# Split-precision F32R output projection in the first block pass, and a shorter lead for the attention schedule

A Trainium2 kernel in raw Bass, reviewed for correctness before it was run.

## The reference

~~~python
import numpy as np
import jax
import jax.numpy as jnp
def _softmax(x, axis=-1):
    return jax.nn.softmax(x, axis=axis)
def _gelu(x):
    return jax.nn.gelu(x, approximate=True)
def _silu(x):
    return jax.nn.silu(x)
def _sigmoid(x):
    return jax.nn.sigmoid(x)
def _layernorm(x, axis=-1, eps=1e-05):
    m = jnp.mean(x, axis=axis, keepdims=True)
    v = jnp.var(x, axis=axis, keepdims=True)
    return (x - m) / jnp.sqrt(v + eps)
def _scatter_add(tgt, idx, src, axis=0):
    return tgt.at[idx].add(src)
def _segment_sum(src, seg, n):
    return jax.ops.segment_sum(src, seg, n)
kernel_name = 'mk_hybrid_d1_jaxref_r4_d22c1f'
def setup_inputs(seed: int=0):
    np.random.seed(seed)
    _w = jnp.asarray
    def _L0_attn_a_setup():
        import jax, jax.numpy as jnp
        import numpy as np
        B, S, D = (4, 512, 256)
        H = 16
        HD = D // H
        key = jax.random.key(seed)
        ks = jax.random.split(key, 6)
        scale = 0.02
        return {'x': jax.random.normal(ks[0], (B, S, D), dtype=jnp.float32), 'W_q': jax.random.normal(ks[1], (D, D), dtype=jnp.float32) * scale, 'W_k': jax.random.normal(ks[2], (D, D), dtype=jnp.float32) * scale, 'W_v': jax.random.normal(ks[3], (D, D), dtype=jnp.float32) * scale, 'W_o': jax.random.normal(ks[4], (D, D), dtype=jnp.float32) * scale, 'b_o': jax.random.normal(ks[5], (D,), dtype=jnp.float32) * scale}
    _L0_attn_a_in = _L0_attn_a_setup()
    def _L0_attn_b_setup():
        import jax, jax.numpy as jnp
        import numpy as np
        from jax import lax
        B, S, H = (8, 1024, 256)
        key = jax.random.key(seed)
        ks = jax.random.split(key, 9)
        x = jax.random.normal(ks[0], (B, S, H), dtype=jnp.float32)
        time_decay = jax.random.normal(ks[1], (H,), dtype=jnp.float32) * 0.01
        time_mix_k = jnp.ones((H,), dtype=jnp.float32) * 0.5
        time_mix_v = jnp.ones((H,), dtype=jnp.float32) * 0.5
        time_mix_r = jnp.ones((H,), dtype=jnp.float32) * 0.5
        sc = 1.0 / np.sqrt(H)
        Wk = jax.random.uniform(ks[2], (H, H), jnp.float32, -sc, sc)
        Wv = jax.random.uniform(ks[3], (H, H), jnp.float32, -sc, sc)
        Wr = jax.random.uniform(ks[4], (H, H), jnp.float32, -sc, sc)
        Wo = jax.random.uniform(ks[5], (H, H), jnp.float32, -sc, sc)
        return {'x': x, 'time_decay': time_decay, 'time_mix_k': time_mix_k, 'time_mix_v': time_mix_v, 'time_mix_r': time_mix_r, 'Wk': Wk, 'Wv': Wv, 'Wr': Wr, 'Wo': Wo}
    _L0_attn_b_in = _L0_attn_b_setup()
    def _L0_ffn_setup():
        import jax, jax.numpy as jnp
        import numpy as np
        D_MODEL = 256
        EXPANSION = 4
        D_HIDDEN = D_MODEL * EXPANSION
        NUM_STAGES = int(np.log2(D_HIDDEN))
        def butterfly(y, weights, dim):
            lead = y.shape[:-1]
            for stage in range(weights.shape[0]):
                s = 2 ** stage
                nb = dim // (2 * s)
                yr = y.reshape(*lead, nb, 2, s)
                a = yr[..., 0, :]
                b = yr[..., 1, :]
                w = weights[stage].reshape(nb, s, 2, 2)
                na = w[..., 0, 0] * a + w[..., 0, 1] * b
                nb2 = w[..., 1, 0] * a + w[..., 1, 1] * b
                y = jnp.stack([na, nb2], axis=-2).reshape(*lead, dim)
            return y
        key = jax.random.key(seed)
        ks = jax.random.split(key, 6)
        B, S = (4, 512)
        x = jax.random.normal(ks[0], (B, S, D_MODEL), jnp.float32)
        W_exp = jax.random.normal(ks[1], (D_MODEL, D_HIDDEN), jnp.float32) * 0.02
        b_exp = jnp.zeros((D_HIDDEN,), jnp.float32)
        up_weights = jax.random.normal(ks[2], (NUM_STAGES, D_HIDDEN // 2, 2, 2), jnp.float32) * 0.02
        up_bias = jnp.zeros((D_HIDDEN,), jnp.float32)
        down_weights = jax.random.normal(ks[3], (NUM_STAGES, D_HIDDEN // 2, 2, 2), jnp.float32) * 0.02
        W_con = jax.random.normal(ks[4], (D_HIDDEN, D_MODEL), jnp.float32) * 0.02
        b_con = jnp.zeros((D_MODEL,), jnp.float32)
        down_bias = jnp.zeros((D_MODEL,), jnp.float32)
        return dict(x=x, W_exp=W_exp, b_exp=b_exp, up_weights=up_weights, up_bias=up_bias, down_weights=down_weights, W_con=W_con, b_con=b_con, down_bias=down_bias)
    _L0_ffn_in = _L0_ffn_setup()
    _d = {'L0_attn_a_x': _L0_attn_a_in['x'], 'L0_attn_a_W_q': _L0_attn_a_in['W_q'], 'L0_attn_a_W_k': _L0_attn_a_in['W_k'], 'L0_attn_a_W_v': _L0_attn_a_in['W_v'], 'L0_attn_a_W_o': _L0_attn_a_in['W_o'], 'L0_attn_a_b_o': _L0_attn_a_in['b_o'], 'L0_attn_b_time_decay': _L0_attn_b_in['time_decay'], 'L0_attn_b_time_mix_k': _L0_attn_b_in['time_mix_k'], 'L0_attn_b_time_mix_v': _L0_attn_b_in['time_mix_v'], 'L0_attn_b_time_mix_r': _L0_attn_b_in['time_mix_r'], 'L0_attn_b_Wk': _L0_attn_b_in['Wk'], 'L0_attn_b_Wv': _L0_attn_b_in['Wv'], 'L0_attn_b_Wr': _L0_attn_b_in['Wr'], 'L0_attn_b_Wo': _L0_attn_b_in['Wo'], 'L0_ffn_W_exp': _L0_ffn_in['W_exp'], 'L0_ffn_b_exp': _L0_ffn_in['b_exp'], 'L0_ffn_up_weights': _L0_ffn_in['up_weights'], 'L0_ffn_up_bias': _L0_ffn_in['up_bias'], 'L0_ffn_down_weights': _L0_ffn_in['down_weights'], 'L0_ffn_W_con': _L0_ffn_in['W_con'], 'L0_ffn_b_con': _L0_ffn_in['b_con'], 'L0_ffn_down_bias': _L0_ffn_in['down_bias']}
    _x0 = _d['L0_attn_a_x']
    _d['L0_attn_a_x'] = jax.random.normal(jax.random.fold_in(jax.random.key(seed), 1), (4, 2048, 256), dtype=_x0.dtype)
    del _x0
    return _d
def reference(L0_attn_a_x, L0_attn_a_W_q, L0_attn_a_W_k, L0_attn_a_W_v, L0_attn_a_W_o, L0_attn_a_b_o, L0_attn_b_time_decay, L0_attn_b_time_mix_k, L0_attn_b_time_mix_v, L0_attn_b_time_mix_r, L0_attn_b_Wk, L0_attn_b_Wv, L0_attn_b_Wr, L0_attn_b_Wo, L0_ffn_W_exp, L0_ffn_b_exp, L0_ffn_up_weights, L0_ffn_up_bias, L0_ffn_down_weights, L0_ffn_W_con, L0_ffn_b_con, L0_ffn_down_bias):
    def _L0_attn_a_ref(x, W_q, W_k, W_v, W_o, b_o):
        import jax, jax.numpy as jnp
        import numpy as np
        B, S, D = (4, 512, 256)
        H = 16
        HD = D // H
        b, s, d = x.shape
        q = (x @ W_q).reshape(b, s, H, HD).transpose(0, 2, 1, 3)
        k = (x @ W_k).reshape(b, s, H, HD).transpose(0, 2, 1, 3)
        v = (x @ W_v).reshape(b, s, H, HD).transpose(0, 2, 1, 3)
        scores = jnp.einsum('bhqd,bhkd->bhqk', q, k)
        causal = jnp.triu(jnp.ones((s, s), dtype=bool), k=1)
        scores = jnp.where(causal, -jnp.inf, scores)
        attn = jax.nn.softmax(scores / jnp.sqrt(jnp.float32(HD)), axis=-1)
        ctx = jnp.einsum('bhqk,bhkd->bhqd', attn, v)
        ctx = ctx.transpose(0, 2, 1, 3).reshape(b, s, d)
        return ctx @ W_o + b_o
    def _L0_attn_b_ref(x, time_decay, time_mix_k, time_mix_v, time_mix_r, Wk, Wv, Wr, Wo):
        import jax, jax.numpy as jnp
        import numpy as np
        from jax import lax
        B, S, H = (8, 1024, 256)
        d = jnp.exp(-jnp.exp(time_decay))
        b, s, h = x.shape
        def step(state, xt):
            new_state = xt + state * d
            return (new_state, state)
        init = jnp.zeros((b, h), dtype=x.dtype)
        _, prev = lax.scan(step, init, jnp.swapaxes(x, 0, 1))
        prev = jnp.swapaxes(prev, 0, 1)
        k_in = x * time_mix_k + prev * (1.0 - time_mix_k)
        v_in = x * time_mix_v + prev * (1.0 - time_mix_v)
        r_in = x * time_mix_r + prev * (1.0 - time_mix_r)
        _k = jnp.einsum('bsh,oh->bso', k_in, Wk)
        v = jnp.einsum('bsh,oh->bso', v_in, Wv)
        r = jax.nn.sigmoid(jnp.einsum('bsh,oh->bso', r_in, Wr))
        out = r * jnp.einsum('bsh,oh->bso', v, Wo)
        return out
    def _L0_ffn_ref(x, W_exp, b_exp, up_weights, up_bias, down_weights, W_con, b_con, down_bias):
        import jax, jax.numpy as jnp
        import numpy as np
        D_MODEL = 256
        EXPANSION = 4
        D_HIDDEN = D_MODEL * EXPANSION
        NUM_STAGES = int(np.log2(D_HIDDEN))
        def butterfly(y, weights, dim):
            lead = y.shape[:-1]
            for stage in range(weights.shape[0]):
                s = 2 ** stage
                nb = dim // (2 * s)
                yr = y.reshape(*lead, nb, 2, s)
                a = yr[..., 0, :]
                b = yr[..., 1, :]
                w = weights[stage].reshape(nb, s, 2, 2)
                na = w[..., 0, 0] * a + w[..., 0, 1] * b
                nb2 = w[..., 1, 0] * a + w[..., 1, 1] * b
                y = jnp.stack([na, nb2], axis=-2).reshape(*lead, dim)
            return y
        h = jnp.einsum('bsd,dh->bsh', x, W_exp) + b_exp
        h = butterfly(h, up_weights, D_HIDDEN)
        h = jax.nn.gelu(h + up_bias, approximate=False)
        h = butterfly(h, down_weights, D_HIDDEN)
        y = jnp.einsum('bsh,hd->bsd', h, W_con) + b_con
        return y + down_bias
    x = L0_attn_a_x
    x = x + _L0_attn_a_ref(_layernorm(x, axis=-1), L0_attn_a_W_q, L0_attn_a_W_k, L0_attn_a_W_v, L0_attn_a_W_o, L0_attn_a_b_o)
    x = x + _L0_ffn_ref(_layernorm(x, axis=-1), L0_ffn_W_exp, L0_ffn_b_exp, L0_ffn_up_weights, L0_ffn_up_bias, L0_ffn_down_weights, L0_ffn_W_con, L0_ffn_b_con, L0_ffn_down_bias)
    x = x + _L0_attn_b_ref(_layernorm(x, axis=-1), L0_attn_b_time_decay, L0_attn_b_time_mix_k, L0_attn_b_time_mix_v, L0_attn_b_time_mix_r, L0_attn_b_Wk, L0_attn_b_Wv, L0_attn_b_Wr, L0_attn_b_Wo)
    x = x + _L0_ffn_ref(_layernorm(x, axis=-1), L0_ffn_W_exp, L0_ffn_b_exp, L0_ffn_up_weights, L0_ffn_up_bias, L0_ffn_down_weights, L0_ffn_W_con, L0_ffn_b_con, L0_ffn_down_bias)
    return x
_drawn_inputs = setup_inputs
def setup_inputs(seed=0):
    import zlib
    import numpy as np
    out = dict(_drawn_inputs(seed))
    spreads = {'L0_attn_b_time_mix_k': (0.5, 0.2),
     'L0_attn_b_time_mix_v': (0.5, 0.6),
     'L0_attn_b_time_mix_r': (0.5, 0.6),
     'L0_ffn_b_exp': (0.0, 0.1),
     'L0_ffn_up_bias': (0.0, 0.1),
     'L0_ffn_b_con': (0.0, 0.1),
     'L0_ffn_down_bias': (0.0, 0.1)}
    factors = {'L0_attn_a_W_q': 8.0,
     'L0_attn_a_W_k': 8.0,
     'L0_attn_a_W_v': 8.0,
     'L0_attn_a_W_o': 8.0,
     'L0_attn_a_b_o': 13.055,
     'L0_attn_b_time_decay': 200.0,
     'L0_attn_b_Wr': 6.018}
    for name, (base, spread) in spreads.items():
        noise = np.random.default_rng([zlib.crc32(name.encode()), seed]).standard_normal(out[name].shape)
        drawn = base * np.exp(spread * noise) if base else spread * noise
        out[name] = jnp.asarray(drawn.astype(out[name].dtype))
    for name, factor in factors.items():
        out[name] = (out[name] * factor).astype(out[name].dtype)
    return out
~~~

## The kernel before

This version passed the check below.

Parts that the change does not touch are left out, as marked.

~~~python
from contextlib import ExitStack
import concourse.bass as bass
from concourse import mybir
F32 = mybir.dt.float32
BF16 = mybir.dt.bfloat16
F32R = mybir.dt.float32r
ALU = mybir.AluOpType
ACT = mybir.ActivationFunctionType
AX = mybir.AxisListType
P = 128
BATCH, SEQ, D = 4, 2048, 256
HEADS, HD = 16, 16
HID = 1024
STAGES = 10
CT = D // P
HT = HID // P
BLK = 512
TT = BLK // P
BPS = SEQ // BLK
NBLK = BATCH * BPS
EPS = 1e-5
GH = 4
HG = HEADS // GH
UNITS = BATCH * HG
KB = SEQ // P
GROUPS = SEQ // BLK
SCALE = float(HD) ** -0.5
NEG = -1e30
LOWEST = -3e38
Q_PART = [0, 0, 1, 1, 0, 2]
K_PART = [0, 1, 0, 1, 2, 0]
PROD = HD * len(Q_PART)
ROWS = PROD + 3
HALVES = ((0, 0), (0, 1), (1, 0))
class Steps:
    LEAD = 38
    RING = 3
    PBUF = 8
    def __init__(self):
        self.tiles = []
        self.plan = {}
        self.round_of_tile = []
        self.first = {}
        rounds = 0
        masked = 0
        self.masked_before = []
        for g in range(GROUPS):
            self.first[g] = len(self.tiles)
            for r in range(2 * g + 1):
                kind = "full" if r < 2 * g else "diag"
                for h in range(GH):
                    self.tiles.append((kind, g, h, 2 * r))
                    self.round_of_tile.append(rounds + 1)
                    self.masked_before.append(masked)
                    masked += kind == "diag"
                last = len(self.tiles) - 1
                late = 2 + (kind == "diag")
# ... lines 58 to 74 left out
        for g in range(GROUPS):
# ... lines 76 to 85 left out
            assert len(self.banks) % 2 == 0
            s = len(self.banks) // 2 - 1 - self.LEAD
            self.add("shift_max", s, (g, len(self.banks)))
            self.add("shift_turn", s + 3, (g,))
            self.add("shift_send", s + 4, (g,))
            assert s + 6 < self.first[g]
        assert len(self.banks) == 2 * self.n and self.n % 4 == 0
        self.add("load", 3 - self.n, ())
        self.add("values", 3 - self.n, ())
# ... lines 95 to 105 left out
    def due(self, kind, step, u, before=True, after=True):
        for rel in (-1, 0, 1):
            if (rel < 0 and not before) or (rel > 0 and not after):
                continue
            for s, what in self.plan[kind]:
                if s == step - rel * self.n:
                    yield (u + rel, rel) + what
    def ring_due(self, step, u):
        s = step % self.n
        end = (self.ring_of_step + [len(self.ring)])[s + 1]
        for at in range(self.ring_of_step[s], end):
            rel, kind, number = self.ring[at]
            v = u + rel + step // self.n
            if not isinstance(v, int) or 0 <= v < UNITS:
                yield v, rel + step // self.n, kind, number, at
    def before(self, at, v):
        rel = self.ring[at][0]
        for back in range(self.RING, 4 * self.RING):
            lap, place = divmod(at - back, len(self.ring))
            other, kind, number = self.ring[place]
            owner = v - rel + other + lap
            if not isinstance(owner, int) or 0 <= owner < UNITS:
                return owner, kind, number
            if isinstance(owner, int) and owner < 0 and kind == "bank":
                return None
        return None
    def banks_due(self, step, u, after=True):
        j = step + self.LEAD
        if j < self.n:
            yield from ((u, 0, 2 * j), (u, 0, 2 * j + 1))
        elif after:
            yield from ((u + 1, 1, 2 * (j - self.n)), (u + 1, 1, 2 * (j - self.n) + 1))
ST = Steps()
def wait(eng, sem, value):
    if isinstance(value, int) and value <= 0:
        return
    eng.wait_ge(sem, value)
# ... lines 143 to 146 left out
LOW = 7
HIGH = STAGES - LOW
def consts_phase(nc, k, w):
    with ExitStack() as ctx:
        sb = lambda n, s, d=F32: ctx.enter_context(nc.sbuf_tensor(n, s, d))
        ps = lambda n, s, d=F32: ctx.enter_context(nc.psum_tensor(n, s, d))
        sem = lambda n: ctx.enter_context(nc.semaphore(n))
# ... lines 154 to 203 left out
        PAIRS = HT // 2
        HIGH_OPS = HIGH * PAIRS * 2
# ... lines 206 to 210 left out
        def _(sp):
# ... lines 212 to 227 left out
            for i, m in enumerate((w.b_o, w.b_con, w.down_bias)):
                sp.dma_start(rows[:, i], m.rearrange("(o n) -> o n", o=1)).then_inc(rows_loaded, 16)
            sp.dma_start(k.w_o[:], w.W_o.rearrange("(t p) n -> p t n", p=P)).then_inc(small_loaded, 16)
            for i, m in enumerate((w.time_decay, w.time_mix_v, w.time_mix_r)):
                sp.dma_start(k.channel[:, i, :], m.rearrange("(t p) -> p t", p=P),
# ... lines 233 to 320 left out
        def _(act):
# ... lines 322 to 325 left out
            for m, stage in enumerate(range(STAGES - 1, LOW - 1, -1)):
                if m:
                    act.wait_ge(high_done, m * PAIRS * 2)
                for n in range(PAIRS):
                    a, _ = pair(stage, n)
                    for r in range(2):
                        act.activation(scaled[:, 2 * n + r, 0:D], down_x[m % 2][:, a, 0:D], ACT.Copy,
                                       scale=high_w[:, 1, stage - LOW, n, r:r + 1]).then_inc(high_scaled, 1)
            for t in range(2):
                act.wait_ge(turned, t + 1)
                act.activation(exp_cols[:, 4 * t:4 * t + 4, 0:D],
                               bank[:, 2 * t:2 * t + 2, :].rearrange("p b (t n) -> p (b t) n", n=D),
                               ACT.Copy).then_inc(exp_copied, 1)
            for i, dst in enumerate((k.w_r, wo_t)):
                act.wait_ge(turned, 3)
                act.activation(dst[:], bank[:, 4 + i].rearrange("p (a n) -> p a n", a=CT), ACT.Copy)\
                    .then_inc(square_copied, 1)
            act.wait_ge(composed, 1)
            act.activation(k.w_vo[:], bank[:, 6].rearrange("p (a n) -> p a n", a=CT), ACT.Copy).then_inc(vo_copied, 1)
            act.wait_ge(small_loaded, 5 * 16)
            act.activation(k.channel[:, 3, :], k.channel[:, 0, :], ACT.Exp).then_inc(k.setup_done, 1)
            act.wait_ge(k.setup_done, 1)
            act.activation(k.channel[:, 4, :], k.channel[:, 3, :], ACT.Exp, scale=-1.0).then_inc(k.setup_done, 1)
            for t in range(HT):
                act.wait_ge(applied, t + 1)
                act.activation(up_x[0][:, t], bank[:, t, 0:D + 1], ACT.Copy).then_inc(up_copied, 1)
            for m, stage in enumerate(range(LOW, STAGES)):
                act.wait_ge(up_copied, HT)
# ... lines 354 to 357 left out
                for n in range(PAIRS):
                    a, _ = pair(stage, n)
                    for r in range(2):
                        act.activation(scaled[:, 2 * n + r], up_x[m % 2][:, a], ACT.Copy,
                                       scale=high_w[:, 0, stage - LOW, n, 2 * r:2 * r + 1]).then_inc(high_scaled, 1)
            for t in range(4):
                act.wait_ge(down_applied, t + 1)
                act.activation(down_matrix[:, 2 * t:2 * t + 2], bank[:, t].rearrange("p (t n) -> p t n", n=D),
                               ACT.Copy).then_inc(down_copied, 1)
            for c in range(CT):
                act.wait_ge(up_turned, c + 1)
                act.activation(up_matrix[:, c], bank[:, 4 + 2 * c:6 + 2 * c].rearrange("p b n -> p (b n)"),
                               ACT.Copy).then_inc(matrix_copied, 1)
            act.wait_ge(matrix_copied, CT)
            act.wait_ge(down_copied, 4)
# ... lines 373 to 415 left out
def project_phase(nc, k, w):
    with ExitStack() as ctx:
        sb = lambda n, s, d=F32: ctx.enter_context(nc.sbuf_tensor(n, s, d))
        sem = lambda n: ctx.enter_context(nc.semaphore(n))
# ... lines 420 to 431 left out
        p_turn = ctx.enter_context(nc.psum_tensor("a_turn", [P, CT, BLK], F32))
        p_qk = ctx.enter_context(nc.psum_tensor("a_qk", [P, 2 * CT, BLK], F32))
        p_v = ctx.enter_context(nc.psum_tensor("a_v", [P, TT, D], F32))
# ... lines 435 to 527 left out
        def _(dve):
# ... lines 529 to 539 left out
            def norm(b, j):
# ... lines 541 to 545 left out
                for a in range(TT):
                    dve.tensor_scalar(xn[:, z, a], x_in[:, z, a], mean_var[:, z, a, 0:1], rstd[:, z, a:a + 1],
                                      ALU.subtract, ALU.mult).then_inc(xn_done, 1)
            def first_rest(b, j):
                t = b * BPS + j
                z = j % 2
                for m in range(2 * CT):
                    wait(dve, part1, 4 * t + m + 1)
                    wait(dve, part3, 4 * (t - 2) + m + 1) if not (isinstance(t, int) and t < 2) else None
                    dve.tensor_tensor(rest[:, z, m], p_qk[:, m], part[:, z, 0, m], ALU.subtract)\
                        .then_inc(rest_done, 1)
# ... lines 557 to 573 left out
            for c in range(CT):
                dve.wait_ge(w_high, c + 1)
                dve.tensor_tensor(w_half[1][:, c], w_raw[:, c], w_half[0][:, c], ALU.subtract).then_inc(w_low, 1)
            low_half_of_turned(0, 0)
            def body(b, j):
# ... lines 579 to 591 left out
        def _(act):
            def turn(b, j):
# ... lines 594 to 597 left out
                for c in range(CT):
                    act.activation(xt[0][:, z, c], p_turn[:, c], ACT.Copy).then_inc(xt_done, 1)
            def body(b, j):
                t = b * BPS + j
# ... lines 602 to 604 left out
                for m in range(2 * CT):
                    wait(act, qk_done, 4 * t + m + 1)
                    if m == 0 and not (isinstance(t, int) and t < 2):
                        wait(act, stored[z], 16 * 2 * CT * (b * (BPS // 2) + j // 2))
                    act.activation(part[:, z, 0, m], p_qk[:, m], ACT.Copy).then_inc(part1, 1)
                wait(act, v_done, t + 1)
                for g in range(HG):
                    act.activation(
                        k.v_all[:, b * HG + g, TT * j:TT * j + TT, :] if isinstance(b, int) else
                        k.v_all[:, bass.ds(b * HG + g, 1), TT * j:TT * j + TT, :].rearrange("p u t d -> p (u t) d"),
                        p_v[:, :, g * GH * HD:(g + 1) * GH * HD], ACT.Copy).then_inc(v_copied, 1)
            act.wait_ge(w_loaded, 3 * 16)
            for c in range(CT):
                act.activation(w_half[0][:, c], w_raw[:, c], ACT.Copy).then_inc(w_high, 1)
            turn(0, 0)
            sequences(act, body)
        @block.tensor
        def _(pe):
# ... lines 623 to 632 left out
            def body(b, j):
# ... lines 634 to 638 left out
                for m in range(2 * CT):
                    wait(pe, rest_done, 4 * (t - 1) + m + 1) if not (isinstance(t, int) and t < 1) else None
                    for c in range(CT):
                        for l, r in HALVES:
# ... lines 643 to 655 left out
def attention_phase(nc, k):
    with ExitStack() as ctx:
        sb = lambda n, s, d=F32: ctx.enter_context(nc.sbuf_tensor(n, s, d))
        ps = lambda n, s, d=F32: ctx.enter_context(nc.psum_tensor(n, s, d))
        sem = lambda n: ctx.enter_context(nc.semaphore(n))
# ... lines 661 to 698 left out
        N, G = ST.n, GROUPS
        def units(eng, step):
            for s in range(-ST.LEAD, 0):
                step(0, 0, s, False, False)
            for z in range(2):
# ... lines 704 to 745 left out
        def _(pool):
# ... lines 747 to 757 left out
            def values(v, z):
                wait(pool, round_done, ST.rounds * (v - 1))
                apart(pool)
                src = k.v_all[:, v] if isinstance(v, int) else \
                    k.v_all[:, bass.ds(v, 1)].rearrange("p u t d -> p (u t) d")
                pool.tensor_copy(v_op[z][:, :, :, 0:HD], src.rearrange("p t (h d) -> p t h d", h=GH))\
# ... lines 764 to 776 left out
            def step(u, z, s, before, after):
                for v, rel in ST.due("values", s, u, False, after):
                    values(v, (z + rel) % 2)
                if 0 <= s < N and ST.tiles[s][0] != "full":
                    kind = ST.tiles[s][0]
                    i = s + N * z
# ... lines 783 to 789 left out
                for v, rel, g, _ in ST.due("shift_max", s, u, before, after):
# ... lines 791 to 795 left out
                    wait(pool, split_step, c + 1)
                    pool.tensor_tensor(neg_rest[:], neg_max[:], shift[:, :, 0, :], ALU.subtract).then_inc(split_step, 1)
                    wait(pool, split_step, c + 2)
                    apart(pool)
                    pool.tensor_copy(shift[:, :, 1, :], neg_rest[:]).then_inc(split_step, 1)
                    wait(pool, split_step, c + 3)
                    pool.tensor_tensor(shift[:, :, 2, :], neg_rest[:], shift[:, :, 1, :], ALU.subtract)\
                        .then_inc(split_step, 1)
            units(pool, step)
        @block.vector
        def _(dve):
            def bank_max(v, j, bank):
                g, pieces = ST.banks[j]
                wait(dve, bank_ready, 2 * N * v + j + 1)
                if not pieces[0][4]:
                    h, qb, key, n, _ = pieces[0]
                    dve.tensor_reduce(part_max[:, h, qb, key // BLK:key // BLK + 1], bank, AX.X, ALU.max)\
# ... lines 813 to 822 left out
            def copy_shift(v, g, bank):
                wait(dve, shift_turned, G * v + g + 1)
                if not (isinstance(v, int) and (v, g) == (0, 0)):
                    y = (g - 1) % 2
                    wait(dve, shift_sent[y], 16 * GH * ((G // 2) * v + (g + 1 if y == 0 else g) // 2))
# ... lines 828 to 851 left out
        def _(act):
            def step(u, z, s, before, after):
                if 0 <= s < N:
                    i = s + N * z
                    wait(act, score_ready, N * u + s + 1)
                    if not (isinstance(u, int) and u == 0 and s < ST.PBUF):
                        if s >= ST.PBUF:
                            wait(act, round_done, ST.rounds * u + ST.round_of_tile[s - ST.PBUF])
# ... lines 860 to 863 left out
                for v, rel, g, rounds in ST.due("o_copy", s, u, before, after):
                    wait(act, round_done, ST.rounds * v + rounds)
                    wait(act, ctx_turned, G * v + g)
                    act.activation(o_t[:], p_o[:], ACT.Copy).then_inc(o_copied, 1)
            units(act, step)
        @block.tensor
        def _(pe):
# ... lines 871 to 906 left out
            def values_product(v, y, g, kind, kb, half, first, rounds, masked):
                if kb == 0 and half == 0:
                    wait(pe, o_copied, G * v + g)
                    if g == 0:
# ... lines 911 to 927 left out
                for h in range(GH):
# ... lines 929 to 932 left out
                    else:
                        last = product(h, kb + 1, P, slot[h], 1, 0, 3 * P, False, False)
                if half and kind == "diag":
                    for h in range(GH):
                        last = product(h, kb + 3, 3 * P, slot[h], 1, 3 * P, P, False, False)
# ... lines 938 to 957 left out
            def step(u, z, s, before, after):
                if 0 <= s < N:
                    scores(u, z, s)
                entries = list(ST.ring_due(s, u))
                for v, rel, *entry in entries[:1]:
                    into_ring(v, rel, z, *entry)
                for v, rel, *what in ST.due("pv", s, u, before, after):
                    values_product(v, (z + rel) % 2, *what)
                for v, rel, *entry in entries[1:]:
                    into_ring(v, rel, z, *entry)
            units(pe, step)
def block_pass(nc, k, w, first):
    name = "d" if first else "e"
    norms = (1,) if first else (0, 1)
    RAW = 4
    with ExitStack() as ctx:
        sb = lambda n, s, d=F32: ctx.enter_context(nc.sbuf_tensor(f"{name}_{n}", s, d))
        ps = lambda n, s, d=F32: ctx.enter_context(nc.psum_tensor(f"{name}_{n}", s, d))
        sem = lambda n: ctx.enter_context(nc.semaphore(f"{name}_{n}"))
        x_in = sb("x_in", [P, 2 if first else 1, TT, D])
        side = sb("side", [P, 2, TT, D])
        a_t = sb("a_t", [P, CT, BLK])
        if not first:
            state = sb("state", [P, CT, 1 + BLK])
            diff = sb("diff", [P, CT, BLK])
            gate = diff[:].rearrange("p c n -> p (c n)").rearrange("p (a n) -> p a n", a=TT)
            v_in = sb("v_in", [P, CT, BLK])
            r_in = sb("r_in", [P, CT, BLK])
        x_mid = sb("x_mid", [P, 2, TT, D])
        x_bias = sb("x_bias", [P, 2, TT, D])
        xn = sb("xn", [P, TT, D])
        x_t = [sb(f"x_t{i}", [P, CT, BLK], F32R) for i in range(2)]
        hidden = [sb(f"hidden{i}", [P, HT, BLK], F32R) for i in range(2)]
        gelu = sb("gelu", [P, RAW, BLK])
        stats = sb("stats", [P, 2, TT, 6])
        mean_var = sb("mean_var", [P, 2, TT, 2])
        var_eps = sb("var_eps", [P, 2, TT])
        rstd = sb("rstd", [P, 2, TT])
        p_turn = ps("turn", [P, CT, BLK])
        p_h = ps("h", [P, 2, BLK])
        p_y = ps("y", [P, TT, D])
        p_w = ps("w", [P, TT, D])
        p_wide = p_w[:].rearrange("p a n -> p (a n)").rearrange("p (c n) -> p c n", c=CT)
        p_layer = p_w if first else p_turn[:].rearrange("p c n -> p (c n)").rearrange("p (a n) -> p a n", a=TT)
        turn_a = sem("turn_a")
        copied_a = sem("copied_a")
        turn_b = sem("turn_b")
        copied_b = sem("copied_b")
        h_ready = sem("h_ready")
        low_b = sem("low_b")
        gelu_done = sem("gelu_done")
        h_high = sem("h_high")
        h_low = sem("h_low")
        w_ready = sem("w_ready")
        w_read = sem("w_read")
        bias_done = sem("bias_done")
        y_ready = sem("y_ready")
        x_ready = sem("x_ready")
        stat_step = {i: sem(f"stat_step{i}") for i in norms}
        stats_done = {i: sem(f"stats_done{i}") for i in norms}
        eps_added = {i: sem(f"eps_added{i}") for i in norms}
        rstd_done = {i: sem(f"rstd_done{i}") for i in norms}
        xn_done = {i: sem(f"xn_done{i}") for i in norms}
        if first:
            biased = sem("biased")
            weights_loaded = [sem(f"weights_loaded{i}") for i in range(4)]
            weights_high = sem("weights_high")
            weights_low = sem("weights_low")
            x_loaded = [sem(f"x_loaded{i}") for i in range(2)]
        else:
            r_ready = sem("r_ready")
            gate_done = sem("gate_done")
            mid_ready = sem("mid_ready")
            carried = sem("carried")
            summed = sem("summed")
            diffed = sem("diffed")
            mixed = sem("mixed")
            stored = [sem(f"stored{i}") for i in range(2)]
        block = ctx.enter_context(nc.Block())
        tiles = "b (n j p) c -> (b n) p j c"
        x_tiles = w.x.rearrange(tiles, n=BPS, p=P)
        out_tiles = w.out.rearrange(tiles, n=BPS, p=P)
        LAST = (BATCH - 1, BPS - 1)
        def sequences(eng, body):
            for j in range(BPS):
                body(0, j)
            with eng.Fori(1, BATCH - 1) as b:
                for j in range(BPS):
                    body(b, j)
            for j in range(BPS):
                body(BATCH - 1, j)
        def following(b, j):
            if isinstance(b, int) and (b, j) == LAST:
                return None
            return (b, j + 1) if j + 1 < BPS else (b + 1, 0)
        def resident(t):
            if isinstance(t, int):
                return k.x_all[:, t]
            return k.x_all[:, bass.ds(t, 1)].rearrange("p u a n -> p (u a) n")
# ... lines 1057 to 1067 left out
        def _(sp):
            def load(b, j):
                t = b * BPS + j
                z = j % 2
                if (t if isinstance(t, int) else 0) == 1:
                    for i, (dram, raw, _, _) in enumerate(pieces):
                        sp.dma_start(raw, dram).then_inc(weights_loaded[i], 16)
# ... lines 1075 to 1096 left out
        def _(pool):
# ... lines 1098 to 1103 left out
            def body(b, j):
# ... lines 1105 to 1118 left out
                ins.then_inc(bias_done, 1)
            if not first:
                inverse_std(0, 0)
            sequences(pool, body)
        @block.vector
        def _(dve):
# ... lines 1125 to 1132 left out
            def norm(i, x, out, t, out_free, out_value):
# ... lines 1134 to 1136 left out
                for a in range(TT):
                    ins = dve.tensor_scalar(out[:, a], x[:, a], mean_var[:, i, a, 0:1], rstd[:, i, a:a + 1],
                                            ALU.subtract, ALU.mult)
                ins.then_inc(xn_done[i], 1)
            def decay_sum(b, j, step):
                t = b * BPS + j
                if step == 0:
                    wait(dve, copied_a, t + 1)
                    if j == 0:
                        dve.memset(state[:, :, 0:1], 0.0).then_inc(carried, 1)
# ... lines 1147 to 1149 left out
                    for c in range(CT):
                        dve.tensor_tensor_scan(state[:, c, 1:BLK + 1],
                                               k.channel[:, 4, c:c + 1].broadcast_to([P, BLK]), a_t[:, c],
                                               state[:, c, 0:1], ALU.mult, ALU.add).then_inc(summed, 1)
                elif step == 1:
                    wait(dve, summed, CT * (t + 1))
                    for c in range(CT):
                        dve.tensor_tensor(diff[:, c], a_t[:, c], state[:, c, 0:BLK], ALU.subtract)\
                            .then_inc(diffed, 1)
                else:
                    m, out = ((2, r_in), (1, v_in))[step - 2]
                    wait(dve, diffed, CT * (t + 1))
                    wait(dve, w_ready, t)
                    for c in range(CT):
                        ins = dve.scalar_tensor_tensor(out[:, c], diff[:, c], k.channel[:, m, c:c + 1],
                                                       state[:, c, 0:BLK], ALU.mult, ALU.add)
                    ins.then_inc(mixed, 1)
            def low_half_of_matrices():
                for i, (_, raw, high, low) in enumerate(pieces):
                    wait(dve, weights_high, i + 1)
                    dve.tensor_tensor(low, raw, high, ALU.subtract).then_inc(weights_low, 1)
            def low_half_of_turned(b, j):
                t = b * BPS + j
                for c in range(CT):
                    wait(dve, copied_b, CT * t + c + 1)
                    dve.tensor_tensor(x_t[1][:, c], p_turn[:, c], x_t[0][:, c], ALU.subtract).then_inc(low_b, 1)
            def low_half_of_hidden(b, j, m):
                t = b * BPS + j
                wait(dve, h_high, HT * t + m + 1)
                dve.tensor_tensor(hidden[1][:, m], gelu[:, m % RAW], hidden[0][:, m], ALU.subtract)\
                    .then_inc(h_low, 1)
            def front(b, j):
                t = b * BPS + j
                z = j % 2
                wait(dve, w_ready, t + 1)
                wait(dve, bias_done, t - 1)
                if first:
                    wait(dve, biased, t + 1)
                    for a in range(2):
                        ins = dve.tensor_tensor(x_mid[:, z, 2 * a:2 * a + 2], p_w[:, 2 * a:2 * a + 2],
                                                x_in[:, z, 2 * a:2 * a + 2], ALU.add)
                    ins.then_inc(w_read, 1)
                else:
# ... lines 1193 to 1198 left out
                    ins = dve.tensor_tensor(x_mid[:, z], gate, resident(t), ALU.add)
                ins.then_inc(mid_ready, 1) if not first else None
                if first:
                    wait(dve, w_read, t + 1)
# ... lines 1203 to 1206 left out
            def statistics_front(b, j):
                if not first:
                    t = b * BPS + j
                    statistics(0, resident(t), t)
            def norm_front(b, j):
                if not first:
                    t = b * BPS + j
                    norm(0, resident(t), x_in[:, 0], t, turn_a, t)
            def back(b, j):
                t = b * BPS + j
                z = j % 2
                wait(dve, y_ready, t + 1)
                wait(dve, bias_done, t + 1)
                if not first and not (isinstance(t, int) and t < 2):
                    wait(dve, stored[z], 16 * (b * (BPS // 2) + j // 2))
                out = resident(t) if first else side[:, z]
                for a in range(2):
                    ins = dve.tensor_tensor(out[:, 2 * a:2 * a + 2], p_y[:, 2 * a:2 * a + 2],
                                            x_bias[:, z, 2 * a:2 * a + 2], ALU.add)
                ins.then_inc(x_ready, 1)
            for j in range(2):
                statistics_front(0, j)
                norm_front(0, j)
            if not first:
                for step in range(4):
                    decay_sum(0, 0, step)
            front(0, 0)
            if first:
                low_half_of_matrices()
            low_half_of_turned(0, 0)
            def body(b, j):
                after = following(b, j)
                later = after and following(*after)
                for m in range(HT):
                    if after and not first and m < 4:
                        decay_sum(*after, m)
                    low_half_of_hidden(b, j, m)
                    if later and m == 4:
                        statistics_front(*later)
                if later:
                    norm_front(*later)
                if after:
                    front(*after)
                    low_half_of_turned(*after)
                back(b, j)
            sequences(dve, body)
        @block.scalar
        def _(act):
            def copy_a(b, j):
                t = b * BPS + j
                wait(act, turn_a, t + 1)
                if first:
                    wait(act, w_ready, t)
                else:
                    wait(act, diffed, CT * t)
                for c in range(CT):
                    ins = act.activation(a_t[:, c], p_wide[:, c], ACT.Copy)
                ins.then_inc(copied_a, 1)
            def copy_b(b, j):
                t = b * BPS + j
                wait(act, turn_b, t + 1)
                wait(act, h_ready, HT * t)
                for c in range(CT):
                    act.activation(x_t[0][:, c], p_turn[:, c], ACT.Copy).then_inc(copied_b, 1)
            def gate_of(b, j):
                if not first:
                    t = b * BPS + j
                    wait(act, r_ready, t + 1)
                    wait(act, mixed, 2 * t + 2)
                    wait(act, w_read, t)
                    for a in range(2):
                        ins = act.activation(gate[:, 2 * a:2 * a + 2], p_w[:, 2 * a:2 * a + 2], ACT.Sigmoid)
                    ins.then_inc(gate_done, 1)
            def gelus(b, j, lo, hi):
                t = b * BPS + j
                for m in range(lo, hi + (hi == HT)):
                    if m < HT:
                        wait(act, h_ready, HT * t + m + 1)
                        wait(act, h_low, HT * t + m + 1 - RAW)
                        act.activation(gelu[:, m % RAW], p_h[:, m % 2], ACT.Gelu,
                                       bias=k.hidden_bias[:, m:m + 1]).then_inc(gelu_done, 1)
                    if m > 0:
                        wait(act, gelu_done, HT * t + m)
                        act.activation(hidden[0][:, m - 1], gelu[:, (m - 1) % RAW], ACT.Copy).then_inc(h_high, 1)
            def high_half_of_matrices():
                for i, (_, raw, high, _) in enumerate(pieces):
                    wait(act, weights_loaded[i], 16)
                    act.activation(high, raw, ACT.Copy).then_inc(weights_high, 1)
            copy_a(0, 0)
            gate_of(0, 0)
            if first:
                high_half_of_matrices()
            copy_b(0, 0)
            def body(b, j):
                after = following(b, j)
                if after:
                    copy_a(*after)
                gelus(b, j, 0, HT)
                if after:
                    gate_of(*after)
                    copy_b(*after)
            sequences(act, body)
        @block.tensor
        def _(pe):
            def turns_a(b, j):
                t = b * BPS + j
                z = j % 2
                if first:
                    wait(pe, x_loaded[z], 16 * (1 + HG) * (b * (BPS // 2) + j // 2 + 1))
                else:
# ... lines 1317 to 1319 left out
                for c in range(CT):
                    for a in range(TT):
                        ins = pe.transpose(p_wide[:, c, a * P:(a + 1) * P], source[:, z if first else 0, a, c * P:(c + 1) * P],
                                           k.ident[:])
                ins.then_inc(turn_a, 1)
            def turns_b(b, j):
                t = b * BPS + j
                wait(pe, xn_done[1], t + 1)
                wait(pe, low_b, CT * t)
                for c in range(CT):
                    for a in range(TT):
                        ins = pe.transpose(p_turn[:, c, a * P:(a + 1) * P], xn[:, a, c * P:(c + 1) * P], k.ident[:])
                ins.then_inc(turn_b, 1)
            def rows_product(out, left, right):
                for a in range(TT):
                    for c in range(CT):
                        ins = pe.matmul(out[:, a], left[:, c, a * P:(a + 1) * P], right[:, c],
                                        start=(c == 0), stop=(c == CT - 1))
                return ins
            def gate_product(b, j):
                if not first:
                    t = b * BPS + j
                    wait(pe, copied_a, t + 1)
                    wait(pe, mixed, 2 * t + 1)
                    rows_product(p_w, r_in, k.w_r).then_inc(r_ready, 1)
            def layer_product(b, j):
                t = b * BPS + j
                if first:
                    wait(pe, copied_a, t + 1)
                    rows_product(p_w, a_t, k.w_o).then_inc(w_ready, 1)
                else:
                    wait(pe, low_b, CT * t)
                    wait(pe, mixed, 2 * t + 2)
                    rows_product(p_layer, v_in, k.w_vo).then_inc(w_ready, 1)
            def up(b, j):
                t = b * BPS + j
                wait(pe, low_b, CT * (t + 1))
                if first and isinstance(t, int) and t == 0:
                    wait(pe, weights_low, 4)
                for m in range(HT):
                    wait(pe, gelu_done, HT * t + m - 1)
                    for c in range(CT):
                        for l, r in HALVES:
                            ins = pe.matmul(p_h[:, m % 2], k.up_half[l][:, c, m * P:(m + 1) * P], x_t[r][:, c],
                                            start=(c == 0 and l + r == 0), stop=(c == CT - 1 and l == 1))
                    ins.then_inc(h_ready, 1)
            def down(b, j, lo, hi):
                t = b * BPS + j
                if lo == 0:
                    wait(pe, h_low, HT * (t + 1))
                    wait(pe, x_ready, t)
                for a in range(lo, hi):
                    for m in range(HT):
                        for l, r in HALVES:
                            ins = pe.matmul(p_y[:, a], hidden[l][:, m, a * P:(a + 1) * P], k.down_half[r][:, m],
                                            start=(m == 0 and l + r == 0), stop=(m == HT - 1 and l == 1))
                if hi == TT:
                    ins.then_inc(y_ready, 1)
# ... lines 1378 to 1395 left out
def hybrid_block(nc, w):
    k = Shared()
    k.q_parts = nc.dram_tensor("q_parts", (UNITS // 2, 3, P, SEQ), BF16, kind="Internal").ap()
    k.k_parts = nc.dram_tensor("k_parts", (UNITS // 2, 3, P, SEQ), BF16, kind="Internal").ap()
    k.ctx = nc.dram_tensor("ctx", (UNITS, SEQ, GH * HD), F32, kind="Internal").ap()
    k.up_dram = nc.dram_tensor("up_matrix_dram", (P, CT, HID), F32, kind="Internal").ap()
    k.down_dram = nc.dram_tensor("down_matrix_dram", (P, HT, D), F32, kind="Internal").ap()
    with ExitStack() as ctx:
        sb = lambda n, s, d=F32: ctx.enter_context(nc.sbuf_tensor(n, s, d))
# ... lines 1405 to 1409 left out
        k.channel = sb("channel", [P, 5, CT])
        k.w_o = sb("w_o", [P, CT, D])
        k.w_r = sb("w_r", [P, CT, D])
        k.w_vo = sb("w_vo", [P, CT, D])
        k.setup_done = ctx.enter_context(nc.semaphore("setup_done"))
        consts_phase(nc, k, w)
        with nc.sbuf_tensor("v_all", [P, UNITS, KB, GH * HD], F32) as v_all:
# ... lines 1417 to 1419 left out
        with ExitStack() as late:
            k.x_all = late.enter_context(nc.sbuf_tensor("x_all", [P, NBLK, TT, D], F32))
            k.up_half = [late.enter_context(nc.sbuf_tensor(f"up_half{i}", [P, CT, HID], F32R)) for i in range(2)]
            k.down_half = [late.enter_context(nc.sbuf_tensor(f"down_half{i}", [P, HT, D], F32R)) for i in range(2)]
            block_pass(nc, k, w, True)
            block_pass(nc, k, w, False)
_INS = {"L0_attn_a_x": "x", "L0_attn_a_W_q": "W_q", "L0_attn_a_W_k": "W_k", "L0_attn_a_W_v": "W_v",
# ... lines 1427 to 1433 left out
def kernel(**inputs):
# ... lines 1435 to 1441 left out
    for name, short in _INS.items():
        a = _np.ascontiguousarray(inputs[name])
        arrays[f"in_{name}"] = a
        args[short] = nc.dram_tensor(f"in_{name}", a.shape, _mybir.dt.from_np(a.dtype), kind="ExternalInput").ap()
    out = nc.dram_tensor("out_0", (BATCH, SEQ, D), _mybir.dt.float32, kind="ExternalOutput").ap()
# ... lines 1447 to 1450 left out
~~~

## The change

The first block pass multiplied the transposed attention context by `W_o` as a plain fp32 matmul. The change splits both operands into high and low F32R halves and sums three F32R products, as the feed-forward matmuls already do. ScalarE writes the high halves, VectorE the low halves, and three new semaphores carry the hand-offs. In attention, `LEAD` drops from 38 to 35, so row-maximum work runs three steps less ahead of the scores and the prologue is shorter.

~~~diff
--- before.py
+++ after.py
@@ -32,9 +32,9 @@
 PROD = HD * len(Q_PART)
 ROWS = PROD + 3
 HALVES = ((0, 0), (0, 1), (1, 0))
 class Steps:
-    LEAD = 38
+    LEAD = 35
     RING = 3
     PBUF = 8
     def __init__(self):
         self.tiles = []
@@ -975,10 +975,13 @@
         ps = lambda n, s, d=F32: ctx.enter_context(nc.psum_tensor(f"{name}_{n}", s, d))
         sem = lambda n: ctx.enter_context(nc.semaphore(f"{name}_{n}"))
         x_in = sb("x_in", [P, 2 if first else 1, TT, D])
         side = sb("side", [P, 2, TT, D])
-        a_t = sb("a_t", [P, CT, BLK])
-        if not first:
+        a_t = sb("a_t", [P, CT, BLK], F32R if first else F32)
+        if first:
+            a_low = sb("a_low", [P, CT, BLK], F32R)
+            wo_half = [sb(f"wo_half{i}", [P, CT, D], F32R) for i in range(2)]
+        else:
             state = sb("state", [P, CT, 1 + BLK])
             diff = sb("diff", [P, CT, BLK])
             gate = diff[:].rearrange("p c n -> p (c n)").rearrange("p (a n) -> p a n", a=TT)
             v_in = sb("v_in", [P, CT, BLK])
@@ -1021,8 +1024,11 @@
         if first:
             biased = sem("biased")
             weights_loaded = [sem(f"weights_loaded{i}") for i in range(4)]
             weights_high = sem("weights_high")
+            wo_high = sem("wo_high")
+            wo_low = sem("wo_low")
+            low_a = sem("low_a")
             weights_low = sem("weights_low")
             x_loaded = [sem(f"x_loaded{i}") for i in range(2)]
         else:
             r_ready = sem("r_ready")
@@ -1167,8 +1173,15 @@
             def low_half_of_matrices():
                 for i, (_, raw, high, low) in enumerate(pieces):
                     wait(dve, weights_high, i + 1)
                     dve.tensor_tensor(low, raw, high, ALU.subtract).then_inc(weights_low, 1)
+            def low_half_of_context(b, j):
+                t = b * BPS + j
+                wait(dve, copied_a, t + 1)
+                wait(dve, w_ready, t)
+                for c in range(CT):
+                    ins = dve.tensor_tensor(a_low[:, c], p_wide[:, c], a_t[:, c], ALU.subtract)
+                ins.then_inc(low_a, 1)
             def low_half_of_turned(b, j):
                 t = b * BPS + j
                 for c in range(CT):
                     wait(dve, copied_b, CT * t + c + 1)
@@ -1229,8 +1242,12 @@
                 norm_front(0, j)
             if not first:
                 for step in range(4):
                     decay_sum(0, 0, step)
+            else:
+                dve.wait_ge(wo_high, 1)
+                dve.tensor_tensor(wo_half[1][:], k.w_o[:], wo_half[0][:], ALU.subtract).then_inc(wo_low, 1)
+                low_half_of_context(0, 0)
             front(0, 0)
             if first:
                 low_half_of_matrices()
             low_half_of_turned(0, 0)
@@ -1240,8 +1257,10 @@
                 for m in range(HT):
                     if after and not first and m < 4:
                         decay_sum(*after, m)
                     low_half_of_hidden(b, j, m)
+                    if after and first and m == 2:
+                        low_half_of_context(*after)
                     if later and m == 4:
                         statistics_front(*later)
                 if later:
                     norm_front(*later)
@@ -1291,8 +1310,10 @@
             def high_half_of_matrices():
                 for i, (_, raw, high, _) in enumerate(pieces):
                     wait(act, weights_loaded[i], 16)
                     act.activation(high, raw, ACT.Copy).then_inc(weights_high, 1)
+            if first:
+                act.activation(wo_half[0][:], k.w_o[:], ACT.Copy).then_inc(wo_high, 1)
             copy_a(0, 0)
             gate_of(0, 0)
             if first:
                 high_half_of_matrices()
@@ -1344,10 +1365,18 @@
                     rows_product(p_w, r_in, k.w_r).then_inc(r_ready, 1)
             def layer_product(b, j):
                 t = b * BPS + j
                 if first:
-                    wait(pe, copied_a, t + 1)
-                    rows_product(p_w, a_t, k.w_o).then_inc(w_ready, 1)
+                    wait(pe, low_a, t + 1)
+                    if isinstance(t, int) and t == 0:
+                        wait(pe, wo_low, 1)
+                    for a in range(TT):
+                        for c in range(CT):
+                            for l, r in HALVES:
+                                ins = pe.matmul(p_w[:, a], (a_t, a_low)[l][:, c, a * P:(a + 1) * P],
+                                                wo_half[r][:, c], start=(c == 0 and l + r == 0),
+                                                stop=(c == CT - 1 and l == 1))
+                    ins.then_inc(w_ready, 1)
                 else:
                     wait(pe, low_b, CT * t)
                     wait(pe, mixed, 2 * t + 2)
                     rows_product(p_layer, v_in, k.w_vo).then_inc(w_ready, 1)
~~~

## The check

The check is the build for the chip, then a run in the instruction-level simulator with its race detector on. The run must end, and the outputs must be finite and agree with the reference within bounds. The ways it can end:

A. it passes
B. a data race: two accesses to the same memory (SBUF, PSUM or DRAM) that nothing orders, a PSUM bank conflict among them
C. a semaphore race: a wait that different increments can meet, or an increment or clear that is not ordered with a wait and can change what the wait sees
D. deadlock or hang: instructions wait on each other for ever, whether the build finds the cycle, the simulator stops, or the run times out
E. NaN or inf turns up in an output or on the way
F. wrong values: finite, but they differ from the reference by more than the check allows
G. a read of memory that was never written or still holds another tile's data, or an access out of bounds
H. the build refuses the kernel: no space, an operand or instruction that the hardware rules do not allow, or a check of the builder such as low-precision accumulation
I. the chip stops the program with an error

## The review, before the run

**p_w, used twice per block.** `turns_a` writes the transposed context through `p_wide`. `copy_a` reads it into `a_t`, VectorE then reads it for `a_low`, and the product overwrites it.
- VectorE waits `copied_a, t + 1`, so the two readers never share a bank at once.
- TensorE waits `low_a, t + 1` before overwriting, which covers both readers.
- `front` still follows `w_ready, t + 1`.

**a_t and a_low reuse.** `copy_a(t)` waits `w_ready, t`. That product itself waited for `low_a` = t, so VectorE's earlier read of `a_t` is ordered too. `a_low` is rewritten only after `wait(dve, w_ready, t)`.

**wo_half.** ScalarE writes half 0 (`wo_high`), VectorE writes half 1 (`wo_low`), and TensorE waits `wo_low` once at t = 0. `k.w_o` landed in the constants phase, where ScalarE waits `small_loaded, 5 * 16`.

**Counts.** `low_a` rises once before the loop and once per `after`: 1 + 15 = 16 for 16 blocks. The three new semaphores each have one producer.

**Deadlock.** VectorE reaches `low_half_of_context(*after)` after hidden tile 2. It needs `copy_a(*after)`, which ScalarE issues before `gelus`. `turns_a(*after)` must already precede `up`, or the earlier version would have hung.

The product must come after `up(b, j)`, because `low_a` now depends on hidden tile 2. TensorE's body is not shown. In the second pass, `mixed, 2 * t + 2` already depends on hidden tile 2, so a shared body has the right order. A special order for the first pass would hang.

**Accumulation.** `start` occurs only at c = 0 with halves (0,0), and `stop` at c = 1 with (1,0). Each `a` finishes before the next begins. Two groups share a bank, but a later start clears written-bits and not data, as the Trainium skill's PSUM page says, so the finished group survives.

**Dtypes and shapes.** All four operands are written as F32R by their producers. The shapes match `down`: 128 columns of weights and N = 256. Only the low-by-low term is dropped.

**Space.** The large tiles of the first pass grow from about 88 to 96 KiB per partition. The second pass already uses about 100 KiB over the same residents.

**LEAD.** The visible rounds give 4(2g+1) tiles per group. The diagonal's leftover 256 columns suggest one more tile, so 5, 13, 21, 29 and n = 68. Then `first` = 0, 5, 18, 39. For g = 3, s = 68 − 1 − 35 = 32, and `s + 6 < first[g]` is 38 < 39. It holds with nothing to spare.

Banks and shift events move together, so their mutual order is unchanged. Only their position against context turns moves. For g = 2, `shift_turn` goes from step 3 to step 6.

**Least trusted place: the ring's tail in the last unit.** `before` looks back only 3 to 11 entries. Once the row-maximum banks stop, it returns None for a context turn. The turns of groups 2 and 3 are 29 steps apart, so their distance is 58 banks, plus the shift turns between, plus 1.

If a context turn falls at about step 4 or 5 after its group ends, the old schedule has two shift turns between, a distance of 61. The new one has a single shift turn, a distance of 60. With three slots, 60 is the same slot.

TensorE's second write would then need some other order after VectorE's read of the first. No wait in the visible code supplies one. The exact step and the body of `into_ring` are not shown, so this stays open. It is the only suspicion left with real weight.

**Numerics.** The three-product split is the scheme of the feed-forward matmuls, which passed.

Chances: A 0.55, B 0.28, C 0.02, D 0.06, E 0.01, F 0.03, G 0.01, H 0.03, I 0.01.

Forecast: A

## The result

The version failed with a data race.

~~~text
PsumBankConflict: PSUM bank conflict (core 0): PE WRITE(p_ring) and the earlier DVE READ(p_ring) both use PSUM bank 6, partitions 0-31, and nothing orders them: the earlier instruction is DVE instruction #4299 and engine PE is only synchronized with DVE instructions through #4297. Two engines may not access one 2048-byte PSUM bank within the same 32-partition quadrant at the same time, reads included and whether or not their bytes overlap (here partitions 0-127 on DVE and 0-127 on PE): the bank is one single-ported RAM per partition and the hardware does not arbitrate. On trn2 the NEFF runs to completion and NRT reports TRAINIUM_NC_ERROR_TYPE_PSUM_COLLISION (NRT_EXEC_COMPLETED_WITH_ERR, code 1004), a colliding read can return corrupted data and a colliding Activation or DVE write is mostly dropped; measured for every pairing of a PE write, an Activation read or write and a DVE read or write in one block, clean across quadrants and across banks. Order the two with a semaphore wait, or put them on different banks. (neuron-cc's scheduler fences such pairs, in a pass concourse does not run; Tile serializes the accesses to each PSUM bank.)
Prior Instruction I-7310 : DVE TensorTensor wait:S[b_ctx_stored]>=992 out=[dt.float32@ctx_out_set:[[256, 128], [1, 256]]] in=[dt.float32@p_ring_set+1024:[[1536, 128], [32, 16], [1, 16]], dt.float32@inv_sum_set:[[16, 128], [1, 16], [0, 16]]] op=AluOpType.mult  update:S[b_ctx_ready]++1
Current Instruction I-14445 :  PE Matmult wait:S[b_o_copied]>=64 out=[dt.float32@p_ring_set+1024:[[1536, 128], [1, 128]]] in=[dt.float32@ident_set:[[128, 128], [1, 128]], dt.float32@o_t_set:[[512, 128], [1, 128]]] start_tensor_calc=True stop_tensor_calc=True is_transpose=True tile_size=(128, 128) tile_position=(0, 0) 
~~~

## The repair

A later version passed the same check. Against the failing version:

~~~diff
--- before.py
+++ after.py
@@ -27,19 +27,19 @@
 SCALE = float(HD) ** -0.5
 NEG = -1e30
 LOWEST = -3e38
 Q_PART = [0, 0, 1, 1, 0, 2]
 K_PART = [0, 1, 0, 1, 2, 0]
 PROD = HD * len(Q_PART)
 ROWS = PROD + 3
 HALVES = ((0, 0), (0, 1), (1, 0))
 class Steps:
-    LEAD = 35
+    LEAD = 38
     RING = 3
     PBUF = 8
     def __init__(self):
         self.tiles = []
         self.plan = {}
         self.round_of_tile = []
         self.first = {}
         rounds = 0
         masked = 0
~~~

## Why

**What the tool names.** Both accesses are to the same slot of the PSUM ring. The partition stride of `p_ring_set` is 1536 fp32, which is three slots of 512, and both access patterns start at `+1024`, so both are in the third slot, bank 6. TensorE transposes `o_t` into it. VectorE had read it earlier, multiplying by `inv_sum` into `ctx_out`.

**Which trips.** The TensorE instruction waits `S[b_o_copied]>=64`. `values_product` waits for `G * v + g` copies before it starts group g, so 64 = 4·15 + 3 + 1. This is the context turn of unit 15, group 3, the last one in the phase. The VectorE read waits `S[b_ctx_stored]>=992`, and 992 = 16·62 = 16·(4·15 + 2). That fits unit 15, group 2, if each context is one store and waits for all earlier ones. The store code is left out.

**Why no order exists.** `before` finds the ring entry that a new entry must wait for. It searches `range(self.RING, 4 * self.RING)`, that is 3 to 11 entries back, and skips entries whose unit is not below `UNITS`. In the last unit the entries just behind the group 3 turn belong to unit 16, which does not exist. All are skipped and `before` returns `None`.

The wait that the instruction does carry, `o_copied`, does not help. ScalarE's `o_copy` waits `round_done` and `ctx_turned`, and neither shown wait names VectorE's context read. The message agrees: TensorE is synchronized with VectorE through #4297, and the read is #4299.

**Why LEAD exposes it.** A missing wait does harm only if the two entries share a slot. The review's count gives 5, 13, 21 and 29 tiles per group, so n = 68, and the group 2 and group 3 turns are 29 steps apart. That is 58 bank entries, plus the shift turns between them, plus 1. Skipped entries still take ring places.

- With `LEAD = 38`, the next unit's shift turns for groups 1 and 2 come at steps 50 and 68 + 3 = 71. If a context turn falls 4 or 5 steps after its group ends, at 43 or 44 and at 72 or 73, both lie between. The distance is 61, and 61 mod 3 = 1.
- With `LEAD = 35`, they come at 53 and 74. Only the first lies between. The distance is 60, a multiple of three, so the slot is the same.

**The repair.** It changes one line, `LEAD = 35` back to `LEAD = 38`. The F32R split of the output projection stays and passes, so `a_low`, `wo_half`, `low_a` and the other new semaphores had no part in the fault.

The repair takes the two accesses off a shared bank. With fixed trip counts the conflict is really gone, so this does not merely hide it from the checker. It adds no order, however: `before` still gives up after 11 entries, and another schedule change can bring the slots together again. Searching `range(self.RING, len(self.ring))` should reach the group 2 turn. That is not run, and `into_ring`, which would have to turn the answer into a wait, is left out.

**Not settled.** The tile counts, the exact step of the context turn and the slot rule are rebuilt, since the lines that fix them are left out. The count of 60 agrees with the shared slot in the message. What #4297 is, and whether further conflicts lie behind the first, is not shown.

## On a chip

Nothing orders the two on a chip either, and the Trainium skill's PSUM page says that the hardware does not arbitrate such a pair: if they overlap, the run ends with status 1004 and the read can return wrong data. By the review's count the write comes about 29 steps after the turn that was read, so an actual overlap may be rare. No run on a chip is shown.

## The review in hindsight

The review found the fault and forecast another letter. It named the place ("the ring's tail in the last unit"), the bounded search in `before`, the pair of turns and the slot arithmetic, "a distance of 60. With three slots, 60 is the same slot." The run agrees with each of these.

The step that went wrong is the weighing after it: "The exact step and the body of `into_ring` are not shown, so this stays open", then 0.55 for A against 0.28 for B. It allowed that some unseen wait or another step would save the schedule.

Two visible facts spoke against an unseen wait. `before` returns `None` for this entry, so the ring's search gives no earlier entry to wait on. The path through ScalarE is printed as well: `o_copy` waits `round_done` and `ctx_turned`, and no shown wait there follows VectorE's context read. By the review's own count, VectorE's bank and shift work for the last unit was also over before the group 2 turn.

The step of the turn could not be read from the visible code. The review had named, as a condition, a range in which the new schedule collides and the old does not, which deserved a larger chance.

## What to carry to other kernels

When a rotating buffer finds its wait by a bounded backward search, check the last trips, where skipped entries can fill the whole search window and no wait comes out. A schedule constant that only moves work in time can also change which slot two distant accesses use, so recompute distances modulo the slot count after changing one. A version that passed may have passed only because two unordered accesses fell in different banks. Order PSUM accesses by bank and quadrant, reads included.
